# Attention schedule: when the value matmuls are issued among the score matmuls on the tensor engine

A Trainium2 kernel in raw Bass, reviewed for correctness before it was run.

## The reference

~~~python
import numpy as np
import jax
import jax.numpy as jnp
def _softmax(x, axis=-1):
    return jax.nn.softmax(x, axis=axis)
def _gelu(x):
    return jax.nn.gelu(x, approximate=True)
def _silu(x):
    return jax.nn.silu(x)
def _sigmoid(x):
    return jax.nn.sigmoid(x)
def _layernorm(x, axis=-1, eps=1e-05):
    m = jnp.mean(x, axis=axis, keepdims=True)
    v = jnp.var(x, axis=axis, keepdims=True)
    return (x - m) / jnp.sqrt(v + eps)
def _scatter_add(tgt, idx, src, axis=0):
    return tgt.at[idx].add(src)
def _segment_sum(src, seg, n):
    return jax.ops.segment_sum(src, seg, n)
kernel_name = 'mk_adaln_d1_jaxref_r4_0504c2'
def setup_inputs(seed: int=0):
    np.random.seed(seed)
    _w = jnp.asarray
    def _L0_attn_setup():
        import jax, jax.numpy as jnp
        import numpy as np
        N_HEAD = 8
        HEAD = 64
        RATIO = 2
        DEG = 2
        N_EMBD = 256
        QKV = (RATIO + 2) * N_HEAD * HEAD
        def _rope(t):
            B, T, h, d = t.shape
            div = 2.0 * np.pi / float(T) ** (np.arange(0, d, 2, dtype=np.float32) / d)
            ang = jnp.arange(T, dtype=jnp.float32)[:, None] * jnp.asarray(div)[None, :]
            sin = jnp.repeat(jnp.sin(ang), 2, axis=-1)[None, :, None, :]
            cos = jnp.repeat(jnp.cos(ang), 2, axis=-1)[None, :, None, :]
            x1 = t[..., ::2]
            x2 = t[..., 1::2]
            rot = jnp.stack((-x2, x1), axis=-1).reshape(t.shape)
            return t * cos + rot * sin
        key = jax.random.key(seed)
        k1, k2, k3 = jax.random.split(key, 3)
        B, T = (1, 512)
        x = jax.random.normal(k1, (B, T, N_EMBD), dtype=jnp.float32)
        w_attn = jax.random.normal(k2, (N_EMBD, QKV + N_HEAD), dtype=jnp.float32) * N_EMBD ** (-0.5)
        w_proj = jax.random.normal(k3, (RATIO * N_HEAD * HEAD, N_EMBD), dtype=jnp.float32) * (RATIO * N_HEAD * HEAD) ** (-0.5)
        ln_w = jnp.ones((HEAD,), dtype=jnp.float32)
        return {'x': x, 'w_attn': w_attn, 'w_proj': w_proj, 'ln_w': ln_w}
    _L0_attn_in = _L0_attn_setup()
    def _L0_ffn_setup():
        import jax, jax.numpy as jnp
        import numpy as np
        E = 8
        TOP_K = 2
        CAP_FACTOR = 1.25
        MIN_CAP = 4
        SCORE_SCALE = 1.0
        def _ffn(x, w1, b1, w2, b2):
            return jax.nn.gelu(x @ w1 + b1, approximate=False) @ w2 + b2
        key = jax.random.key(seed)
        ks = jax.random.split(key, 6)
        B, S, D, I = (4, 512, 256, 1024)
        std = 0.02
        return {'x': jax.random.normal(ks[0], (B, S, D), jnp.float32), 'Wr': jax.random.normal(ks[1], (E, D), jnp.float32) * std, 'W1': jax.random.normal(ks[2], (E, D, I), jnp.float32) * std, 'b1': jnp.zeros((E, I), jnp.float32), 'W2': jax.random.normal(ks[3], (E, I, D), jnp.float32) * std, 'b2': jnp.zeros((E, D), jnp.float32), 'fw1': jax.random.normal(ks[4], (D, I), jnp.float32) * std, 'fb1': jnp.zeros((I,), jnp.float32), 'fw2': jax.random.normal(ks[5], (I, D), jnp.float32) * std, 'fb2': jnp.zeros((D,), jnp.float32)}
    _L0_ffn_in = _L0_ffn_setup()
    _L0_c = _w((lambda *s: np.random.randn(*s).astype(np.float32) * 0.05)(2, 256))
    _L0_wmod = _w((lambda *s: np.random.randn(*s).astype(np.float32) * 0.05)(256, 6 * 256) * 256 ** (-0.5))
    _d = {'L0_attn_x': _L0_attn_in['x'], 'L0_attn_w_attn': _L0_attn_in['w_attn'], 'L0_attn_w_proj': _L0_attn_in['w_proj'], 'L0_attn_ln_w': _L0_attn_in['ln_w'], 'L0_ffn_Wr': _L0_ffn_in['Wr'], 'L0_ffn_W1': _L0_ffn_in['W1'], 'L0_ffn_b1': _L0_ffn_in['b1'], 'L0_ffn_W2': _L0_ffn_in['W2'], 'L0_ffn_b2': _L0_ffn_in['b2'], 'L0_ffn_fw1': _L0_ffn_in['fw1'], 'L0_ffn_fb1': _L0_ffn_in['fb1'], 'L0_ffn_fw2': _L0_ffn_in['fw2'], 'L0_ffn_fb2': _L0_ffn_in['fb2'], 'L0_c': _L0_c, 'L0_wmod': _L0_wmod}
    _x0 = _d['L0_attn_x']
    _d['L0_attn_x'] = jax.random.normal(jax.random.fold_in(jax.random.key(seed), 1), (2, 2048, 256), dtype=_x0.dtype)
    del _x0
    return _d
def reference(L0_attn_x, L0_attn_w_attn, L0_attn_w_proj, L0_attn_ln_w, L0_ffn_Wr, L0_ffn_W1, L0_ffn_b1, L0_ffn_W2, L0_ffn_b2, L0_ffn_fw1, L0_ffn_fb1, L0_ffn_fw2, L0_ffn_fb2, L0_c, L0_wmod):
    def _L0_attn_ref(x, w_attn, w_proj, ln_w):
        import jax, jax.numpy as jnp
        import numpy as np
        N_HEAD = 8
        HEAD = 64
        RATIO = 2
        DEG = 2
        N_EMBD = 256
        QKV = (RATIO + 2) * N_HEAD * HEAD
        def _rope(t):
            B, T, h, d = t.shape
            div = 2.0 * np.pi / float(T) ** (np.arange(0, d, 2, dtype=np.float32) / d)
            ang = jnp.arange(T, dtype=jnp.float32)[:, None] * jnp.asarray(div)[None, :]
            sin = jnp.repeat(jnp.sin(ang), 2, axis=-1)[None, :, None, :]
            cos = jnp.repeat(jnp.cos(ang), 2, axis=-1)[None, :, None, :]
            x1 = t[..., ::2]
            x2 = t[..., 1::2]
            rot = jnp.stack((-x2, x1), axis=-1).reshape(t.shape)
            return t * cos + rot * sin
        B, T, C = x.shape
        h, d, r = (N_HEAD, HEAD, RATIO)
        hq = r * h
        qkvg = x @ w_attn
        q = qkvg[..., :hq * d].reshape(B, T, hq, d)
        k = qkvg[..., hq * d:(hq + h) * d].reshape(B, T, h, d)
        v = qkvg[..., (hq + h) * d:QKV].reshape(B, T, h, d)
        log_g = jax.nn.log_sigmoid(6.906768 + qkvg[..., QKV:])
        q = _rope(q)
        k = _rope(k)
        k = jnp.repeat(k, r, axis=2)
        v = jnp.repeat(v, r, axis=2)
        log_G = jnp.repeat(jnp.cumsum(log_g, axis=1), r, axis=2).transpose(0, 2, 1)
        scale = 1.0 / d ** 0.5
        s = jnp.einsum('bthd,bshd->bhts', q, k) * scale
        logits = DEG * jnp.log(jnp.abs(s) + 1e-30) + log_G[:, :, :, None] - log_G[:, :, None, :]
        mask = jnp.tril(jnp.ones((T, T), dtype=bool))
        logits = jnp.where(mask, logits, -jnp.inf)
        m = jax.lax.stop_gradient(jnp.max(logits, axis=-1, keepdims=True))
        a = jnp.exp(logits - m)
        if DEG % 2 == 1:
            a = a * jnp.sign(s)
        a = jnp.where(mask, a, 0.0)
        num = jnp.einsum('bhts,bshd->bthd', a, v)
        den = jnp.sum(a, axis=-1).transpose(0, 2, 1)
        y = num / (den[..., None] + 1e-06)
        mu = jnp.mean(y, axis=-1, keepdims=True)
        var = jnp.mean((y - mu) ** 2, axis=-1, keepdims=True)
        y = (y - mu) / jnp.sqrt(var + 1e-09) * ln_w
        return y.reshape(B, T, hq * d) @ w_proj
    def _L0_ffn_ref(x, Wr, W1, b1, W2, b2, fw1, fb1, fw2, fb2):
        import jax, jax.numpy as jnp
        import numpy as np
        E = 8
        TOP_K = 2
        CAP_FACTOR = 1.25
        MIN_CAP = 4
        SCORE_SCALE = 1.0
        def _ffn(x, w1, b1, w2, b2):
            return jax.nn.gelu(x @ w1 + b1, approximate=False) @ w2 + b2
        B, S, D = x.shape
        T = B * S
        x_flat = x.reshape(T, D)
        logits = x_flat @ Wr.T * SCORE_SCALE
        probs = jax.nn.softmax(logits, axis=-1)
        topk_scores, topk_experts = jax.lax.top_k(probs, TOP_K)
        topk_scores = topk_scores / jnp.clip(topk_scores.sum(-1, keepdims=True), 1e-09, None)
        cap = max(int(CAP_FACTOR * (T * TOP_K / E)), MIN_CAP)
        y_fb = _ffn(x_flat, fw1, fb1, fw2, fb2)
        y_flat = jnp.zeros_like(x_flat)
        fallback = jnp.zeros((T,), bool)
        tok_ids = jnp.arange(T, dtype=jnp.int32)
        for e in range(E):
            match = topk_experts == e
            elig = match.any(-1) & ~fallback
            pos = jnp.cumsum(elig) - 1
            kept = elig & (pos < cap)
            overflow = elig & (pos >= cap)
            slot = jnp.where(kept, pos, cap)
            buf = jnp.zeros((cap + 1,), jnp.int32).at[slot].set(tok_ids)
            vmask = jnp.zeros((cap + 1,), bool).at[slot].set(kept)
            idx = buf[:cap]
            valid = vmask[:cap]
            x_e = x_flat[idx]
            y_e = _ffn(x_e, W1[e], b1[e], W2[e], b2[e])
            w_tok = (topk_scores * match).sum(-1)
            w = jnp.where(valid, w_tok[idx], 0.0)
            y_flat = y_flat.at[idx].add(y_e * w[:, None])
            y_flat = jnp.where(overflow[:, None], y_fb, y_flat)
            fallback = fallback | overflow
        return y_flat.reshape(B, S, D)
    x = L0_attn_x
    mod = (_silu(L0_c) @ L0_wmod).reshape(L0_c.shape[0], 6, 1, -1)
    sa, ca, ga, sb, cb, gb = (mod[:, 0], mod[:, 1], mod[:, 2], mod[:, 3], mod[:, 4], mod[:, 5])
    ga = (2 * (ga >= 0) - 1) * jnp.maximum(jnp.abs(ga), 0.25)
    gb = (2 * (gb >= 0) - 1) * jnp.maximum(jnp.abs(gb), 0.25)
    h = _layernorm(x, axis=-1) * (1 + ca) + sa
    x = x + ga * _L0_attn_ref(h, L0_attn_w_attn, L0_attn_w_proj, L0_attn_ln_w)
    h = _layernorm(x, axis=-1) * (1 + cb) + sb
    x = x + gb * _L0_ffn_ref(h, L0_ffn_Wr, L0_ffn_W1, L0_ffn_b1, L0_ffn_W2, L0_ffn_b2, L0_ffn_fw1, L0_ffn_fb1, L0_ffn_fw2, L0_ffn_fb2)
    return x
_drawn_inputs = setup_inputs
def setup_inputs(seed=0):
    import zlib
    import numpy as np
    out = dict(_drawn_inputs(seed))
    spreads = {'L0_attn_ln_w': (1.0, 0.2),
     'L0_ffn_b1': (0.0, 0.8),
     'L0_ffn_b2': (0.0, 0.465),
     'L0_ffn_fb1': (0.0, 0.1),
     'L0_ffn_fb2': (0.0, 0.1)}
    factors = {'L0_ffn_W1': 3.015, 'L0_ffn_W2': 2.807}
    for name, (base, spread) in spreads.items():
        noise = np.random.default_rng([zlib.crc32(name.encode()), seed]).standard_normal(out[name].shape)
        drawn = base * np.exp(spread * noise) if base else spread * noise
        out[name] = jnp.asarray(drawn.astype(out[name].dtype))
    for name, factor in factors.items():
        out[name] = (out[name] * factor).astype(out[name].dtype)
    return out
~~~

## The kernel before

This version passed the check below.

Parts that the change does not touch are left out, as marked.

~~~python
from contextlib import ExitStack
import concourse.bass as bass
from concourse import mybir
from concourse.alu_op_type import AluOpType as ALU
F32 = mybir.dt.float32
F32R = mybir.dt.float32r
U32 = mybir.dt.uint32
I32 = mybir.dt.int32
ACT = mybir.ActivationFunctionType
AX = mybir.AxisListType
P = 128
B, T, D = 2, 2048, 256
NTOK = B * T
NT = T // P
NTT = NTOK // P
KD = D // P
HEADS, KVH, HD = 16, 8, 64
QW, KW = HEADS * HD, KVH * HD
QKV = QW + 2 * KW
PAIRS = B * KVH
TB = 512
NB = T // TB
ST = TB // P
E, INNER, CAP = 8, 1024, 1280
KI = INNER // P
GATE_BIAS = 6.906768
LN_EPS = 1e-5
CREDIT = 16
# ... lines 29 to 32 left out
class Program:
    def __init__(self, nc, ctx, tag):
        self.nc, self.ctx, self.tag, self.sems = nc, ctx, tag, []
    def sbuf(self, name, shape, dt=F32):
        return self.ctx.enter_context(self.nc.sbuf_tensor(f"{self.tag}_sb_{name}", shape, dt))
    def psum(self, name, shape, dt=F32):
        return self.ctx.enter_context(self.nc.psum_tensor(f"{self.tag}_ps_{name}", shape, dt))
    def sem(self, name):
        self.sems.append(self.nc.alloc_semaphore(f"{self.tag}_{name}"))
# ... lines 42 to 64 left out
def rows_memory(nc, store):
# ... lines 66 to 68 left out
    rows.w_in = nc.alloc_semaphore("rows_w_in")
# ... lines 70 to 117 left out
def project(nc, keep, early, x, q_rows, k_rows, v_cent, gate_logit):
    BLOCKS, PC, QC = NTOK // TB, 6, 4
    HC = P // (HD // 2)
    XY, EO, HL, VR = 2, 3, 3, 2
    ON_POOL = (1, 4)
# ... lines 123 to 446 left out
            def values(n, i):
                u = n * ST + i
                if u == 0:
                    pe.wait_ge(wv_lo_done, 1)
                if u:
                    pe.wait_ge(v_done, u)
                order = terms(n, wv_hi, wv_lo)
                for j, (left, w, k) in enumerate(order):
                    last = nc.tensor.matmul(pv[:, :], left[:, n % 2, k, i * P:(i + 1) * P], w[:, k, :],
                                            start=(j == 0), stop=(j == len(order) - 1))
                last.then_inc(v_mm, 1)
            def gates(n):
                pe.wait_ge(h_done, n + 1)
                if n:
                    pe.wait_ge(gate_out, n)
                for k in range(KD):
                    last = nc.tensor.matmul(pg[:, :], early.wv[:, k, KW:KW + KVH], h[:, k, :], start=(k == 0), stop=(k == KD - 1))
                last.then_inc(gate_mm, 1)
            pe.wait_ge(early.wv_in, 48)
            for k in range(KD):
                for j in range(0, KW, P):
                    last = nc.tensor.transpose(pc[0][:, k, j:j + P], early.wv[:, k, j:j + P], keep.ident[:, :])
            last.then_inc(wv_turned, 1)
            transpose_in(0)
            pe.wait_ge(wv_T_done, 1)
            for k in range(KD):
                for j in range(0, KW, P):
                    last = nc.tensor.matmul(pc[1][:, k, j:j + P], wv_T[:, k, j:j + P], basis_sb[:, :], start=True, stop=True)
            last.then_inc(wv_mm, 1)
            table(0)
            gates(0)
            pair(0, 0)
            table(1)
            pair(0, 1)
            table(2)
            table(3)
            for n in range(BLOCKS):
                if n:
                    gates(n)
                    pair(n, 0)
                    pair(n, 1)
                values(n, 0)
                pair(n, 2)
                values(n, 1)
                if n + 1 < BLOCKS:
                    transpose_in(n + 1)
                pair(n, 3)
                values(n, 2)
                pair(n, 4)
                values(n, 3)
                pair(n, 5)
        return m.sems
def first_pair_memory(nc, ctx):
    first = Keep()
    m = Program(nc, ctx, "first")
    first.q = m.sbuf("q", [P, 2, T], F32R)
    first.k = m.sbuf("k", [P, 2, T], F32R)
    first.v = m.sbuf("v", [P, NT, HD])
    first.pair_in, first.part_in = m.sem("pair_in"), m.sem("part_in")
    return first
def load_scored(sp, b, j, at, q_rows, k_rows, q_sb, k_sb, arrived):
    for half in range(2):
        rows = slice(half * HD, (half + 1) * HD)
        sp.dma_start(q_sb[rows, :, at].bitcast(F32), q_rows[b, j * 2 + half, :, :, :, at].rearrange("a w f t -> (w f) a t")).then_inc(arrived, 16)
        sp.dma_start(k_sb[rows, :, at].bitcast(F32), k_rows[b, j, :, :, :, at].rearrange("a w f t -> (w f) a t")).then_inc(arrived, 16)
def load_values(sp, b, j, v_cent, v_sb, arrived):
    sp.dma_start(v_sb[:, :, :], v_cent[b, j, :, :, :]).then_inc(arrived, 16)
def decays(nc, keep, first, rows, used_up, gate_logit, half_log, q_rows, k_rows, v_cent):
    CH = P // PAIRS
    CL = T // CH
    with ExitStack() as ctx:
        m = Program(nc, ctx, "dec")
        names = ("x", "mag", "e", "w", "lnw", "u", "sc")
        g = {s: m.sbuf(s, [P, CL]) for s in names}
        inv = m.sbuf("inv", [P, CL])
        one = m.sbuf("one", [P, CL])
        tot = m.sbuf("tot", [P, 1])
        pt = m.psum("pt", [P, 1])
        pn = [m.psum(f"pn{i}", [P, P]) for i in range(CL // P)]
        RR = 4
        RW = 2 * D
        pr = [m.psum(f"pr{i}", [P, RW]) for i in range(RR)]
        chunks = [(b, n) for b in range(B) for n in range(6 * D // RW)]
        row_mm, row_done = m.sem("row_mm"), m.sem("row")
        x_in, mag_done, e_done, w_done, ln_done, scan_done, carry_mm, sum_done, turned, stored, chain = (
            m.sem(s) for s in ("x_in", "mag", "e", "w", "ln", "scan", "carry", "sum", "turned", "stored", "chain"))
        block = ctx.enter_context(nc.Block())
        @block.sync
        def _(sp):
            sp.dma_start(g["x"][:, :], gate_logit.rearrange("b h (c t) -> (b h c) t", t=CL)).then_inc(x_in, 16)
            load_scored(sp, 0, 0, slice(0, T // 2), q_rows, k_rows, first.q, first.k, first.part_in)
            load_values(sp, 0, 0, v_cent, first.v, first.part_in)
            load_scored(sp, 0, 0, slice(T // 2, T), q_rows, k_rows, first.q, first.k, first.pair_in)
            sp.wait_ge(sum_done, 1)
            sp.dma_start(half_log.rearrange("r (c t) -> (r c) t", t=CL), g["sc"][:, :]).then_inc(stored, 16)
            sp.wait_ge(stored, 16)
        @block.gpsimd
        def _(pool):
            nc.clear_and_free_semaphores(used_up)
        @block.scalar
        def _(act):
            def copy_row(i):
                b, n = chunks[i]
                act.wait_ge(row_mm, i + 1)
                nc.scalar.activation(keep.mod[:, b, 2 * n:2 * n + 2, :], pr[i % RR][:, :].rearrange("p (s d) -> p s d", s=2),
                                     ACT.Copy).then_inc(row_done, 1)
            act.wait_ge(mag_done, 1)
            nc.scalar.activation(g["e"][:, :], g["mag"][:, :], ACT.Exp, scale=-1.0).then_inc(e_done, 1)
            act.wait_ge(w_done, 1)
            nc.scalar.activation(g["lnw"][:, :], g["w"][:, :], ACT.Ln).then_inc(ln_done, 1)
            for i in range(RR):
                copy_row(i)
            act.wait_ge(turned, 1)
            for i in range(CL // P):
                nc.scalar.activation(keep.neg_half[:, :, i::CL // P],
                                     pn[i][:, :].rearrange("p (r c) -> p r c", r=PAIRS), ACT.Copy, scale=-1.0)
            for i in range(RR, len(chunks)):
                copy_row(i)
        @block.vector
        def _(dve):
            c = Chain(dve, chain)
            c.link(nc.vector.memset(one[:, :], 1.0))
            dve.wait_ge(x_in, 16)
            c.link(nc.vector.tensor_scalar(g["x"][:, :], g["x"][:, :], GATE_BIAS, None, ALU.add))
            nc.vector.scalar_tensor_tensor(g["mag"][:, :], g["x"][:, :], -1.0, g["x"][:, :], ALU.mult, ALU.max).then_inc(mag_done, 1)
            dve.wait_ge(e_done, 1)
            nc.vector.tensor_scalar(g["w"][:, :], g["e"][:, :], 1.0, None, ALU.add).then_inc(w_done, 1)
            dve.wait_ge(w_done, 1)
            c.link(nc.vector.reciprocal(inv[:, :], g["w"][:, :]))
            c.link(nc.vector.scalar_tensor_tensor(g["u"][:, :], g["w"][:, :], -1.0, g["e"][:, :], ALU.add, ALU.subtract))
            c.link(nc.vector.tensor_tensor(g["u"][:, :], g["u"][:, :], inv[:, :], ALU.mult))
            dve.wait_ge(ln_done, 1)
            c.link(nc.vector.tensor_tensor(g["u"][:, :], g["u"][:, :], g["lnw"][:, :], ALU.subtract))
            c.link(nc.vector.scalar_tensor_tensor(g["u"][:, :], g["x"][:, :], 0.0, g["u"][:, :], ALU.min, ALU.add))
            c.link(nc.vector.tensor_scalar(g["u"][:, :], g["u"][:, :], 0.5, None, ALU.mult))
            c.link(nc.vector.tensor_tensor_scan(g["mag"][:, :], one[:, :], g["u"][:, :], 0.0, ALU.mult, ALU.add))
            nc.vector.tensor_copy(tot[:, :], g["mag"][:, CL - 1:CL]).then_inc(scan_done, 1)
            dve.wait_ge(carry_mm, 1)
            c.link(nc.vector.tensor_copy(tot[:, :], pt[:, :]))
            nc.vector.tensor_scalar(g["sc"][:, :], g["mag"][:, :], tot[:, :], None, ALU.add).then_inc(sum_done, 1)
        @block.tensor
        def _(pe):
            def row(i):
                b, n = chunks[i]
                if i >= RR:
                    pe.wait_ge(row_done, i - RR + 1)
                for k in range(KD):
                    last = nc.tensor.matmul(pr[i % RR][:, :], rows.silu[:, b, k, :], rows.w[:, k, n * RW:(n + 1) * RW],
                                            start=(k == 0), stop=(k == KD - 1))
                last.then_inc(row_mm, 1)
            pe.wait_ge(rows.w_in, 32)
            for i in range(RR):
                row(i)
            pe.wait_ge(scan_done, 1)
            nc.tensor.matmul(pt[:, :], keep.before[:, :], tot[:, :], start=True, stop=True).then_inc(carry_mm, 1)
            pe.wait_ge(sum_done, 1)
            for i in range(CL // P):
                last = nc.tensor.transpose(pn[i][:, :], g["sc"][:, i * P:(i + 1) * P], keep.ident[:, :])
            last.then_inc(turned, 1)
            for i in range(RR, len(chunks)):
                row(i)
GUARD = 1e-15
PATTERN = ("o1 d3 o1 d3 x0 o1 d3 o1 d3 "
           "o2 o2 d1 o2 d1 o2 x3 o2 d1 o2 d1 o2 o2 "
           "o3 d2 o3 d2 o3 x1 o3 d2 o3 d2 o3 o3 d0 o3 d0 x2 o3 o3 d0 o3 d0 o3")
CARRIED = ("d3", "x3", "x0")
def attention_places():
    kinds, count, pattern = {"o": "off", "d": "diag", "x": "max"}, {}, []
    for word in PATTERN.split():
        s = count.get(word, 0)
        count[word] = s + 1
        pattern.append((word in CARRIED, kinds[word[0]], int(word[1]), s))
    N = len(pattern)
    place = {}
    for body in range(PAIRS + 1):
        for n, (carried, kind, i, s) in enumerate(pattern):
            q = body - carried
            if 0 <= q < PAIRS:
                place[q, kind, i, s] = body * N + n
    return N, place
class Order:
    def __init__(self, places):
        self.ops = sorted(places, key=lambda op: (places[op], op))
        self.rank = {op: k for k, op in enumerate(self.ops)}
    def count(self, op):
        return self.rank[op] + 1
    def __iter__(self):
        return iter(self.ops)
def attend(nc, keep, first, store, q_rows, k_rows, v_cent, half_log, num_rows):
    N, place = attention_places()
    OFFS, OWNS = (1, 2, 3), (3, 1, 2, 0)
    A, SR = 8, 3
    offs = [op for op in place if op[1] == "off"]
    diags = [op for op in place if op[1] == "diag"]
    maxes = [op for op in place if op[1] == "max"]
    def last_off(q, i):
        return (q, "off", i, ST * i - 1)
    def last_own(q, i):
        return (q, "diag", i, ST - 1)
    def values_at(op):
        d = place[op] + (2.5 if op[1] == "off" else 5.5)
        return d if int(d) % 2 else d + 1
    def max_at(op):
        if op[1] == "off":
            return place[op] + 1.8 if op[3] else place[op[:3] + (1,)] + 1.79
        return place[op] + 4.8
    blocks = [(q, i) for q in range(PAIRS) for i in OFFS]
    owns = [(q, i) for q in range(PAIRS) for i in OWNS]
    s_order = Order(place)
    av_order = Order({op: values_at(op) for op in offs + diags})
    sq_order = Order({op: place[op] + (0 if op[1] == "off" else 2.2) for op in offs + diags})
    dec_order = Order({op: place[op] - 5 for op in diags})
    et_order = Order({(q, i): place[q, "off", i, 0] + 0.5 for q, i in blocks})
    max_order = Order({op: max_at(op) for op in offs + diags})
    own_order = Order({op: place[op] + 0.3 for op in diags})
    row_order = Order({op: place[op] + 0.6 for op in maxes})
    scale_order = Order({(q, i): max_at(last_off(q, i)) + 0.01 for q, i in blocks})
    part_order = Order({(q, i): values_at(last_off(q, i)) + 1.2 for q, i in blocks})
    total_order = Order({(q, i): values_at(last_own(q, i)) + 1.2 for q, i in owns})
    slots = Order({op: place[op] for op in offs + diags})
    pe_todo = [(place[op], "s", op) for op in place] + [(values_at(op), "av", op) for op in offs + diags]
    act_todo = [(place[op] + (0 if op[1] == "off" else 2.2), "sq", op) for op in offs + diags]
    act_todo += [(place[op] - 5, "dec", op) for op in diags]
    act_todo += [(place[q, "off", i, 0] + 0.5, "et", (q, i)) for q, i in blocks]
    act_todo += [(q * N + N * 0.85, "factors", (q + 1,)) for q in range(PAIRS - 1)]
    dve_todo = [(max_at(op), "max", op) for op in offs + diags]
    dve_todo += [(place[op] + 0.3, "own", op) for op in diags]
    dve_todo += [(place[op] + 0.6, "row", op) for op in maxes]
    dve_todo += [(max_at(last_off(q, i)) + 0.01, "scale", (q, i)) for q, i in blocks]
    dve_todo += [(values_at(last_off(q, i)) + 1.2, "part", (q, i)) for q, i in blocks]
    dve_todo += [(values_at(last_own(q, i)) + 1.2, "total", (q, i)) for q, i in owns]
    pe_todo.sort(), act_todo.sort(), dve_todo.sort()
    def slot(op):
        return s_order.rank[op] % SR
    def slot_user(op):
        k = s_order.rank[op] - SR
        return s_order.ops[k] if k >= 0 else None
    def a_slot(op):
        return slots.rank[op] % A
    def a_user(op):
        k = slots.rank[op] - A
        return slots.ops[k] if k >= 0 else None
    def block_before(order, op, n):
        k = order.rank[op] - n
        return order.ops[k] if k >= 0 else None
    def key_of(op):
        return op[3] if op[1] == "off" else op[2] * ST + op[3]
    def left(op):
        return 0 if op[1] == "off" else op[3] * P
    with ExitStack() as ctx:
        m = Program(nc, ctx, "att")
        q_sb = [first.q, m.sbuf("q1", [P, 2, T], F32R)]
        k_sb = [first.k, m.sbuf("k1", [P, 2, T], F32R)]
        v_sb = [first.v, m.sbuf("v1", [P, NT, HD])]
        hb = [m.sbuf(f"hb{i}", [P, T]) for i in range(2)]
        nh = m.sbuf("nh", [P, 2, NT])
        f = m.sbuf("f", [P, 2, NB - 1, NT - ST])
        fg = m.sbuf("fg", [P, 2, NB - 1, NT - ST])
        neg2 = m.sbuf("neg2", [P, 2, NB])
        et = m.sbuf("et", [P, 2, TB])
        dec = m.sbuf("dec", [P, 2, ST, TB])
        a = m.sbuf("a", [P, A, 2, TB])
        acc = store[:, :].rearrange("p (i h c) -> p i h c", i=NB, h=2)
        part = m.sbuf("part", [P, 2, TB])
        num = m.sbuf("num", [P, 2, TB])
        s_ps = [m.psum(f"s{i}", [P, 2, TB]) for i in range(SR)]
        off_ps = m.psum("off", [P, TB])
        own_ps = m.psum("own", [P, TB])
        pair_in = [first.pair_in, m.sem("pair_in1")]
        logs_in = [m.sem(f"logs_in{i}") for i in range(2)]
        num_st = [m.sem(f"num_st{i}") for i in range(2)]
        prep_done, et_done, exp_done, dec_done = (m.sem(s) for s in ("prep", "et", "exp", "dec"))
        s_done, sq_done, own_done, av_done, max_done, row_done, num_done, scaled, part_done = (
            m.sem(s) for s in ("s", "sq", "own", "av", "max", "row", "num", "scaled", "part"))
        FIRST_PART, FIRST_REST, LOADS = 16 * 5, 16 * 4, 16 * 5
        block = ctx.enter_context(nc.Block())
        def wait(eng, sem, order, op):
            if op is not None:
                eng.wait_ge(sem, order.count(op))
        def arrived(eng, q):
            eng.wait_ge(pair_in[q % 2], LOADS * (q // 2) + (LOADS if q % 2 else FIRST_REST))
        def logs_arrived(eng, q):
            eng.wait_ge(logs_in[q % 2], 16 * (q // 2 + 1))
        @block.sync
        def _(sp):
            def load_logs(q):
                sp.dma_start(hb[q % 2][:, :], half_log[q, None, :].to_broadcast([P, T])).then_inc(logs_in[q % 2], 16)
            def load(q):
                load_scored(sp, q // KVH, q % KVH, slice(0, T), q_rows, k_rows, q_sb[q % 2], k_sb[q % 2], pair_in[q % 2])
                load_values(sp, q // KVH, q % KVH, v_cent, v_sb[q % 2], pair_in[q % 2])
                load_logs(q)
            load_logs(0)
            load(1)
            for n, (q, i) in enumerate(total_order):
                sp.wait_ge(num_done, n + 1)
                sp.dma_start(num_rows[q, :, i * TB:(i + 1) * TB], num[:, n % 2, :]).then_inc(num_st[n % 2], 16)
                if i == 3 and q + 2 < PAIRS:
                    load(q + 2)
            for i in range(2):
                sp.wait_ge(num_st[i], 16 * PAIRS * NB // 2)
        @block.gpsimd
        def _(pool):
            for n, (q, _, i, j) in enumerate(dec_order):
                pool.wait_ge(exp_done, n + 1)
                tile = dec[:, OWNS.index(i) % 2, j, 0:P]
                nc.gpsimd.affine_select(out=tile, in_=tile, compare_op=ALU.is_ge, fill=0.0, base=0,
                                        pattern=[[1, P]], channel_multiplier=-1).then_inc(dec_done, 1)
        @block.scalar
        def _(act):
            def factors(q):
                p = q % 2
                nc.scalar.activation(nh[:, p, :], keep.neg_half[:, q, :], ACT.Copy).then_inc(prep_done, 1)
                act.wait_ge(prep_done, q * 3 + 1)
                for i in range(1, NB):
                    last = nc.scalar.activation(f[:, p, i - 1, 0:ST * i], nh[:, p, 0:ST * i], ACT.Exp,
                                                bias=hb[p][:, i * TB:i * TB + 1])
                last.then_inc(prep_done, 1)
                act.wait_ge(prep_done, q * 3 + 2)
                for i in range(1, NB):
                    nc.scalar.activation(fg[:, p, i - 1, 0:ST * i], f[:, p, i - 1, 0:ST * i], ACT.Copy, scale=GUARD)
                nc.scalar.activation(neg2[:, p, :], hb[p][:, 0::TB], ACT.Copy, scale=-2.0).then_inc(prep_done, 1)
                act.wait_ge(prep_done, q * 3 + 3)
            def query_factor(q, i):
                n = et_order.rank[q, i]
                wait(act, part_done, part_order, block_before(part_order, (q, i), 2))
                wait(act, scaled, scale_order, block_before(scale_order, (q, i), 2))
                nc.scalar.activation(et[:, n % 2, :], hb[q % 2][:, i * TB:(i + 1) * TB], ACT.Exp, scale=2.0,
                                     bias=neg2[:, q % 2, i:i + 1]).then_inc(et_done, 1)
            def decay(op):
                q, _, i, j = op
                p, w = q % 2, TB - j * P
                wait(act, own_done, own_order, block_before(own_order, op, 2 * ST))
                nc.scalar.activation(dec[:, OWNS.index(i) % 2, j, 0:w], hb[p][:, i * TB + j * P:(i + 1) * TB], ACT.Exp,
                                     bias=nh[:, p, i * ST + j:i * ST + j + 1]).then_inc(exp_done, 1)
            def square(op):
                q, kind, i, s = op
                p, x, c = q % 2, a[:, a_slot(op), :, :], left(op)
                if kind == "off":
                    wait(act, av_done, av_order, a_user(op))
                    wait(act, max_done, max_order, a_user(op))
                    act.wait_ge(s_done, s_order.count(op))
                    nc.scalar.activation(x, s_ps[slot(op)][:, :, :], ACT.Square,
                                         scale=f[:, p, i - 1, s:s + 1], bias=fg[:, p, i - 1, s:s + 1]).then_inc(sq_done, 1)
                else:
                    act.wait_ge(own_done, own_order.count(op))
                    nc.scalar.activation(x[:, :, c:TB], x[:, :, c:TB], ACT.Square).then_inc(sq_done, 1)
            logs_arrived(act, 0)
            factors(0)
            for _, what, op in act_todo:
                if what == "sq":
                    square(op)
                elif what == "dec":
                    decay(op)
                elif what == "et":
                    query_factor(*op)
                else:
                    logs_arrived(act, *op)
                    factors(*op)
        @block.vector
        def _(dve):
            def maximum(op):
                q, kind, i, s = op
                x, y, c = acc[:, i, :, :], a[:, a_slot(op), :, :], left(op)
                if kind == "off" and s == 0:
                    return
                dve.wait_ge(sq_done, sq_order.count(op))
                if kind == "diag" and s == 0 and i == 0:
                    nc.vector.tensor_copy(x, y).then_inc(max_done, 1)
                elif kind == "off" and s == 1:
                    nc.vector.tensor_tensor(x, a[:, a_slot((q, "off", i, 0)), :, :], y, ALU.max).then_inc(max_done, 2)
                else:
                    if kind == "diag" and s == 0:
                        dve.wait_ge(scaled, scale_order.count((q, i)))
                    else:
                        dve.wait_ge(max_done, max_order.count((q, kind, i, s - 1)))
                    nc.vector.tensor_tensor(x[:, :, c:TB], x[:, :, c:TB], y[:, :, c:TB], ALU.max).then_inc(max_done, 1)
            def scale(q, i):
                x = acc[:, i, :, :]
                dve.wait_ge(max_done, max_order.count(last_off(q, i)))
                dve.wait_ge(et_done, et_order.count((q, i)))
                nc.vector.tensor_tensor(x, x, et[:, et_order.rank[q, i] % 2, None, :].to_broadcast([P, 2, TB]), ALU.mult).then_inc(scaled, 1)
            def own_scores(op):
                _, _, i, j = op
                w = TB - j * P
                wait(dve, av_done, av_order, a_user(op))
                wait(dve, max_done, max_order, a_user(op))
                dve.wait_ge(s_done, s_order.count(op))
                dve.wait_ge(dec_done, dec_order.count(op))
                nc.vector.scalar_tensor_tensor(a[:, a_slot(op), :, j * P:TB], s_ps[slot(op)][:, :, j * P:TB], GUARD,
                                               dec[:, OWNS.index(i) % 2, j, None, 0:w].to_broadcast([P, 2, w]),
                                               ALU.add, ALU.mult).then_inc(own_done, 1)
            def before_own(q, i):
                n = et_order.rank[q, i] % 2
                dve.wait_ge(av_done, av_order.count(last_off(q, i)))
                dve.wait_ge(et_done, et_order.count((q, i)))
                nc.vector.tensor_tensor(part[:, n, :], off_ps[:, :], et[:, n, :], ALU.mult).then_inc(part_done, 1)
            def total(q, i):
                n = total_order.rank[q, i]
                dve.wait_ge(av_done, av_order.count(last_own(q, i)))
                dve.wait_ge(num_st[n % 2], n // 2 * 16)
                if i == 0:
                    nc.vector.tensor_copy(num[:, n % 2, :], own_ps[:, :]).then_inc(num_done, 1)
# ... lines 849 to 870 left out
        def _(pe):
# ... lines 872 to 880 left out
            def scores(op):
# ... lines 882 to 884 left out
                if kind == "max":
# ... lines 886 to 890 left out
                    return
                if kind == "off" and s == 0 and q == 0 and i == 1:
                    pe.wait_ge(first.part_in, FIRST_PART)
                if kind == "off" and s == 0 and i == (1 if q else 2):
                    arrived(pe, q)
                key, c = key_of(op), left(op)
# ... lines 897 to 904 left out
            def values(op):
                q, kind, i, s = op
                c = left(op)
                if s == 0 and kind == "off":
                    wait(pe, part_done, part_order, block_before(part_order, (q, i), 1))
                if s == 0 and kind == "diag":
                    wait(pe, num_done, total_order, block_before(total_order, (q, i), 1))
                pe.wait_ge(sq_done, sq_order.count(op))
                ps = off_ps if kind == "off" else own_ps
                for h in range(2):
                    last = nc.tensor.matmul(ps[h * HD:(h + 1) * HD, c:TB], v_sb[q % 2][:, key_of(op), :], a[:, a_slot(op), h, c:TB],
                                            start=(s == 0), stop=(s == (ST * i if kind == "off" else ST) - 1))
                last.then_inc(av_done, 1)
            for _, what, op in pe_todo:
# ... lines 919 to 922 left out
def close_attention(nc, keep, x, w_proj, ln_w, w_router, basis, num_rows, h2_rows):
    with ExitStack() as ctx:
# ... lines 925 to 963 left out
        ROW_OPS = 9
# ... lines 965 to 967 left out
        def turns(eng, turn, fold=None):
            LAST = 7
# ... lines 970 to 1064 left out
        def _(dve):
# ... lines 1066 to 1090 left out
            HEAD_OPS, NORM_OPS = 3, 2
# ... lines 1092 to 1189 left out
def choose(nc, keep, lanes, upto, total):
    SH = [P, NTT, E]
    FAR = float(1 << 20)
# ... lines 1193 to 1294 left out
def experts(nc, keep, w1, b1, w2, b2, token, spare, h2_rows, total):
    XT = CAP // P
    GT = 2
    NG, W = XT // GT, GT * P
    RING = 4
    YR = 4
    CUT = 1024
    LT = (E + 1) * XT
    CH = 4
    LR = 4
    TURNS = 2 * NT // CH
    ROUND = 1.5 * 2.0 ** 23
    with ExitStack() as ctx:
# ... lines 1308 to 1334 left out
        NC = len(cuts)
# ... lines 1336 to 1665 left out
def finish(nc, total, out):
    with ExitStack() as ctx:
# ... lines 1668 to 1670 left out
        PARTS = 4
# ... lines 1672 to 1773 left out
def build(nc, dr):
    with ExitStack() as ctx:
# ... lines 1776 to 1791 left out
        scratch = lambda name, shape: nc.dram_tensor(name, shape, F32, kind="Internal").ap()
# ... lines 1793 to 1821 left out
_INS = ['L0_attn_x', 'L0_attn_w_attn', 'L0_attn_w_proj', 'L0_attn_ln_w', 'L0_ffn_Wr', 'L0_ffn_W1', 'L0_ffn_b1',
# ... lines 1823 to 1849 left out
def kernel(**inputs):
# ... lines 1851 to 1855 left out
    dr = {name: nc.dram_tensor(name, a.shape, mybir.dt.from_np(a.dtype), kind="ExternalInput").ap() for name, a in arrays.items()}
    dr["out"] = nc.dram_tensor("out", (B, T, D), F32, kind="ExternalOutput").ap()
# ... lines 1858 to 1861 left out
~~~

## The change

The attention phase lays score matmuls, value matmuls, squares, maxima and evacuations on one shared timeline, sorts it per engine, and derives their semaphore counts from the sorted orders. The change rounds the value-matmul time up to a three-step grid instead of a two-step one. The tensor engine then runs three score steps and a batch of value matmuls, so it switches less often between the two kinds of work. The minimum lag behind the scores stays about two steps for off-diagonal tiles and five for diagonal ones.

~~~diff
--- before.py
+++ after.py
@@ -643,10 +643,10 @@
         return (q, "off", i, ST * i - 1)
     def last_own(q, i):
         return (q, "diag", i, ST - 1)
     def values_at(op):
-        d = place[op] + (2.5 if op[1] == "off" else 5.5)
-        return d if int(d) % 2 else d + 1
+        d = place[op] + (2 if op[1] == "off" else 5)
+        return d + (2 - d) % 3 + 0.5
     def max_at(op):
         if op[1] == "off":
             return place[op] + 1.8 if op[3] else place[op[:3] + (1,)] + 1.79
         return place[op] + 4.8
~~~

## The check

The check is the build for the chip, then a run in the instruction-level simulator with its race detector on. The run must end, and the outputs must be finite and agree with the reference within bounds. The ways it can end:

A. it passes
B. a data race: two accesses to the same memory (SBUF, PSUM or DRAM) that nothing orders, a PSUM bank conflict among them
C. a semaphore race: a wait that different increments can meet, or an increment or clear that is not ordered with a wait and can change what the wait sees
D. deadlock or hang: instructions wait on each other for ever, whether the build finds the cycle, the simulator stops, or the run times out
E. NaN or inf turns up in an output or on the way
F. wrong values: finite, but they differ from the reference by more than the check allows
G. a read of memory that was never written or still holds another tile's data, or an access out of bounds
H. the build refuses the kernel: no space, an operand or instruction that the hardware rules do not allow, or a check of the builder such as low-precision accumulation
I. the chip stops the program with an error

## The review, before the run

The change touches only `values_at`. It feeds `av_order`, `part_order`, `total_order`, the PE list and the DVE "part" and "total" entries.

**Counts.** The waits on `av_done`, `part_done` and `num_done` take their counts from an `Order` with the same key and tie-break as the engine list, so increments and waits still agree. Semaphore races look unlikely.

**New grid.** Off-diagonal values land at ceil3(place)+2.5 and diagonal values at ceil3(place)+5.5. The pattern has N = 9+13+22 = 44 words. 44 is even, so the old grid fell the same way in every body. 44 mod 3 is 2, so the new grid falls differently in three successive bodies, and each phase needs its own check.

**`a` ring (A = 8).** The latest diagonal value is at place+7.5. The next user is at least 8 places later, so its `own` or `sq` comes after that value matmul. Safe.

**`own_ps`.** Successive diagonal blocks meet at steps 8/11, 19/23, 31/34 and 42/45, at least three apart. They never share a batch. `total` at +1.2 precedes the next batch. Accumulation order is also kept. Safe.

**Score slots (SR = 3).** They depend on `place`, not on `values_at`. Unchanged.

**`off_ps`.** This single bank passes from block to block. With `s == 0`, PE waits on `part_done` of the preceding block. DVE performs that `part` at `values_at(last_off)+1.2`. This is safe only if every earlier DVE entry can finish with PE stopped at that value matmul. On the old grid the last matmul of one block and the first of the next were always two steps apart (9.5/11.5, 23.5/25.5, 45.5/47.5 in body 0). On the new grid they can share a time t. DVE must then clear everything before t+1.2, including an `own` at t+0.8 or a `row` at t+1.1 for the score at t+0.5. PE issues that score only after the blocked matmul.

- **o1 to o2, body 0 (places 7 and 9).** Both land at 11.5, and part is at 12.7. Place 12 is `o2`, which adds no `own` or `row`. `own` at 11.3 uses place 11, already issued. Passes.
- **o2 to o3, body 0 (places 21 and 22).** Values at 23.5 and 26.5. Passes.
- **o3 of pair 0 to o1 of pair 1 (places 43 and 44).** Both land at 47.5. PE issues (0,off,3,11), then stops at (1,off,1,0) until part (0,3). DVE has that part at 48.7. Place 48 is step 4 of body 1, `x0`, whose `row` sits at 48.6. It consumes the score of place 48, which PE would issue after 47.5. The body of `row` is not shown, but it must wait for its score. That closes a cycle.
- **o2 to o3, pair 1 (places 65 and 66).** Both land at 68.5: 67+1+0.5 and 68+0+0.5. PE stops at (1,off,3,0), waiting for `part_done` ≥ 5. DVE has part (1,2) at 69.7. Place 69 is step 25, `d2`, so `own` (1,diag,2,1) stands at 69.3. It waits through `dve.wait_ge(s_done, s_order.count(op))`. PE's score at 69 comes after 68.5. The waits on both sides of this cycle are in code shown.

Engine queues are in order, so neither side can step around the other. Pair 0's main body can run; the stop comes at the hand-over to pair 1, or at the latest inside pair 1.

**Races, numerics, space.** No buffer, shape or dtype changes, and each reuse keeps its wait. Arithmetic is unchanged.

The least trustworthy place is the `s == 0 and kind == "off"` wait in `values`, set against the +1.2 offset of `part`.

A 4%, B 1.5%, C 1%, D 91%, E 0.5%, F 1%, G 0.5%, H 0.4%, I 0.1%.

Forecast: D

## The result

The version deadlocked.

~~~text
DeadlockException: Deadlock detected!
simulate(): machine quiescent with 21 timeline(s) still parked — deadlock:
  core 0 I-10372: parked on SemWait { wait: SyncWait { sync_type: semaphore, id: 127, ant_name: Some("att_part"), wait_mode: sem_ge_imm, wait_value: Some(3), wait_reg: None }, receive_overhead_ns: 12 }
  core 0 I-2714: parked on SemWait { wait: SyncWait { sync_type: semaphore, id: 125, ant_name: Some("att_num"), wait_mode: sem_ge_imm, wait_value: Some(3), wait_reg: None }, receive_overhead_ns: 0 }
  core 0 I-2958: parked on SemWait { wait: SyncWait { sync_type: semaphore, id: 117, ant_name: Some("att_exp"), wait_mode: sem_ge_imm, wait_value: Some(17), wait_reg: None }, receive_overhead_ns: 35 }
  core 0 I-2960: parked on DeviceAcquire { device: Engine { engine: Pool, component: WAIT_STAGE }, role: OTHER, parts: DeviceParts { mask: 65535, mode: 0 } }
  core 0 I-2962: parked on DeviceAcquire { device: Engine { engine: Pool, component: WAIT_STAGE }, role: OTHER, parts: DeviceParts { mask: 65535, mode: 0 } }
  core 0 I-2964: parked on DeviceAcquire { device: Engine { engine: Pool, component: WAIT_STAGE }, role: OTHER, parts: DeviceParts { mask: 65535, mode: 0 } }
  core 0 I-2966: parked on DeviceAcquire { device: Engine { engine: Pool, component: WAIT_STAGE }, role: OTHER, parts: DeviceParts { mask: 65535, mode: 0 } }
  core 0 I-2968: parked on DeviceAcquire { device: Engine { engine: Pool, component: WAIT_STAGE }, role: OTHER, parts: DeviceParts { mask: 65535, mode: 0 } }
  core 0 I-2970: parked on DeviceAcquire { device: Engine { engine: Pool, component: WAIT_STAGE }, role: OTHER, parts: DeviceParts { mask: 65535, mode: 0 } }
  core 0 I-2972: parked on DeviceAcquire { device: Engine { engine: Pool, component: WAIT_STAGE }, role: OTHER, parts: DeviceParts { mask: 65535, mode: 0 } }
  core 0 I-2974: parked on DeviceAcquire { device: Engine { engine: Pool, component: WAIT_STAGE }, role: OTHER, parts: DeviceParts { mask: 65535, mode: 0 } }
  core 0 I-2982: parked on DeviceAcquire { device: Engine { engine: Pool, component: ISSUE_QUEUE }, role: OTHER, parts: DeviceParts { mask: 65535, mode: 0 } }
  core 0 I-3614: parked on SemWait { wait: SyncWait { sync_type: semaphore, id: 119, ant_name: Some("att_s"), wait_mode: sem_ge_imm, wait_value: Some(44), wait_reg: None }, receive_overhead_ns: 8 }
  core 0 I-3616: parked on DeviceAcquire { device: Engine { engine: Activation, component: WAIT_STAGE }, role: OTHER, parts: DeviceParts { mask: 65535, mode: 0 } }
  core 0 I-3618: parked on
~~~

## The repair

A later version passed the same check. Against the failing version:

~~~diff
--- before.py
+++ after.py
@@ -655,32 +655,32 @@
     s_order = Order(place)
     av_order = Order({op: values_at(op) for op in offs + diags})
     sq_order = Order({op: place[op] + (0 if op[1] == "off" else 2.2) for op in offs + diags})
     dec_order = Order({op: place[op] - 5 for op in diags})
     et_order = Order({(q, i): place[q, "off", i, 0] + 0.5 for q, i in blocks})
     max_order = Order({op: max_at(op) for op in offs + diags})
     own_order = Order({op: place[op] + 0.3 for op in diags})
     row_order = Order({op: place[op] + 0.6 for op in maxes})
     scale_order = Order({(q, i): max_at(last_off(q, i)) + 0.01 for q, i in blocks})
-    part_order = Order({(q, i): values_at(last_off(q, i)) + 1.2 for q, i in blocks})
-    total_order = Order({(q, i): values_at(last_own(q, i)) + 1.2 for q, i in owns})
+    part_order = Order({(q, i): values_at(last_off(q, i)) + 0.25 for q, i in blocks})
+    total_order = Order({(q, i): values_at(last_own(q, i)) + 0.25 for q, i in owns})
     slots = Order({op: place[op] for op in offs + diags})
     pe_todo = [(place[op], "s", op) for op in place] + [(values_at(op), "av", op) for op in offs + diags]
     act_todo = [(place[op] + (0 if op[1] == "off" else 2.2), "sq", op) for op in offs + diags]
     act_todo += [(place[op] - 5, "dec", op) for op in diags]
     act_todo += [(place[q, "off", i, 0] + 0.5, "et", (q, i)) for q, i in blocks]
     act_todo += [(q * N + N * 0.85, "factors", (q + 1,)) for q in range(PAIRS - 1)]
     dve_todo = [(max_at(op), "max", op) for op in offs + diags]
     dve_todo += [(place[op] + 0.3, "own", op) for op in diags]
     dve_todo += [(place[op] + 0.6, "row", op) for op in maxes]
     dve_todo += [(max_at(last_off(q, i)) + 0.01, "scale", (q, i)) for q, i in blocks]
-    dve_todo += [(values_at(last_off(q, i)) + 1.2, "part", (q, i)) for q, i in blocks]
-    dve_todo += [(values_at(last_own(q, i)) + 1.2, "total", (q, i)) for q, i in owns]
+    dve_todo += [(values_at(last_off(q, i)) + 0.25, "part", (q, i)) for q, i in blocks]
+    dve_todo += [(values_at(last_own(q, i)) + 0.25, "total", (q, i)) for q, i in owns]
     pe_todo.sort(), act_todo.sort(), dve_todo.sort()
     def slot(op):
         return s_order.rank[op] % SR
     def slot_user(op):
         k = s_order.rank[op] - SR
         return s_order.ops[k] if k >= 0 else None
     def a_slot(op):
         return slots.rank[op] % A
     def a_user(op):
~~~

## Which parts matter

Each of these was run through the same check:

- only the part of the repair at lines 664 to 665 (from `part_order = Order({(q, i): values_at(last_off(q, i)) + 1.2 for q, i i`) of the failing version: deadlocked, as before
- only the part of the repair at lines 676 to 677 (from `dve_todo += [(values_at(last_off(q, i)) + 1.2, "part", (q, i)) for q, `) of the failing version: passed the check

## Why

The fault is a timing relation in the per-engine lists. `return d + (2 - d) % 3 + 0.5` puts value matmuls on a three-step grid. The evacuation of `off_ps` still sits at `values_at(last_off(q, i)) + 1.2` in `dve_todo`. The bank has one buffer, and each new block waits on it through `wait(pe, part_done, part_order, block_before(part_order, (q, i), 1))`.

At the hand-over from pair 0 to pair 1, (0,off,3,11) is at place 43 and (1,off,1,0) at place 44. Their times are 45+2+0.5 and 46+1+0.5, so both are 47.5. On the old grid they were 45.5 and 47.5, with the evacuation at 46.7.

PE order around this point:
- the score of place 47;
- the values at 47.5: (0,diag,0,2), (0,diag,0,3), (0,off,3,11), then (1,off,1,0);
- the score of place 48, which is `x0` of pair 0.

DVE order:
- `own` of place 47 at 47.3;
- the maximum of (1,off,1,1) at 47.8;
- `row` of place 48 at 48.6;
- `part` (0,3) at 48.7.

PE stops at (1,off,1,0), whose wait precedes the score of place 48. It waits for the third `part`. DVE holds that `part` behind `row`, which needs the score PE has not issued. The body of `row` is left out above. By elimination it must be the blocker: the entries ahead of it need no score later than place 47, and `part` itself needs a value matmul already issued.

The message fits this count:
- `att_part` at 3 is the wait for (0,3), the third block.
- `att_num` at 3 is the total of (0,0). It is also at 48.7 and sorts after `part`.
- Body 0 issues 38 scores, because its four `d3`, `x3` and `x0` belong to no pair. Places 44 to 49 are then ranks 38 to 43, so `att_s` at 44 is place 49, (1,off,1,2). ACT waits there in `square`.
- `att_exp` at 17 is the first own-block decay of pair 1, at ACT time 50, behind that square.

The ACT, Pool and SP waits are consequences of the cycle. DVE's own wait is not in the printed part of the message.

The repair places `part` and `total` at +0.25. `part` (0,3) moves to 47.75, before `row` at 48.6. In general a value time is x.5, and the evacuation is now at x.75. An `own` or `row` ahead of it is at x.3 or x.6 at the latest. It needs a score of place x or earlier, which PE issued before stopping. The instructions are really reordered, so this is a cure.

The runs of parts decide which lines count. The two `dve_todo` lines alone passed. The two `Order` lines alone deadlocked as before. Each `Order` is built with one constant offset, so changing it leaves every rank and every wait count as it was. Those two lines only keep the listing consistent.

The two `dve_todo` lines were not run apart. By count, the `part` line should suffice. Successive diagonal blocks meet at steps 8/11, 19/23, 31/34 and 42/45, so their value times are at least three apart, and `total` at +1.2 would still precede the next block. This is not run.

A second cycle, between (1,off,2,7) and (1,off,3,0) at 68.5, follows from the same arithmetic. The run stopped before reaching it.

## On a chip

On a chip this would hang too, since the cycle lies in the order of the instruction streams and not in the checker. The Trainium skill's "PSUM — Partial Sum Buffer" gives the Vector queue as strict FIFO and matmuls as running in program order, and "Debugging Trainium Hangs" lists unsatisfiable semaphore waits as a cause of kernel hangs. No chip run is shown.

## The review in hindsight

The review was right in the letter and in the place. The deciding step was to ask whether "every earlier DVE entry can finish with PE stopped at that value matmul", and then to compute value times for hand-overs beyond body 0 as well, because 44 is not a multiple of 3. Body 0's inner hand-overs pass that test, so checking only the hand-overs inside pair 0 would have missed the fault.

It named the stop exactly: PE at (1,off,1,0) waiting for `part` (0,3), with `row` at 48.6 ahead of `part` at 48.7. The message's `att_part` wait of 3 is that wait.

Since the body of `row` is left out, it also worked out a second cycle, at 68.5 in pair 1, in which the waits on both sides are printed. The run never got that far, but the forecast did not depend on the hidden body of `row`. It also separated agreeing counts from progress, and cleared `own_ps` by the three-step gap. No real flaw stands out.

## What to carry to other kernels

When a schedule's times are rounded to a coarser grid, look for successive users of a single buffer that now fall on the same time. Then read the releasing engine's list up to the release, and check that no entry there needs something the stalled engine issues later. If the grid does not divide the pattern's length, do this for each phase, not only for the first trip. Wait counts derived from the same sort as the instructions can all be right while the order still deadlocks.
